# A change to a kernel

A Trainium2 kernel in Tile for eight cores. Each change is traced through the code before it is run; then its result is given, and at the end why.

## The inputs

From the reference program:

~~~python
kernel_name = 'mk_macaron_d1_jaxref_r8_55cd96'
~~~

The reference program's inputs, by name, type and shape, before any split over the cores:

~~~text
L0_attn_x: bfloat16 [8, 512, 128]
L0_attn_w_qkv: bfloat16 [3072, 128]
L0_attn_w_fproj: bfloat16 [64, 32]
L0_attn_b_fproj: bfloat16 [64]
L0_attn_w_out: bfloat16 [128, 1024]
L0_attn_b_out: bfloat16 [128]
L0_ffn_gate_w: bfloat16 [8, 128]
L0_ffn_we_gate: bfloat16 [8, 128, 128]
L0_ffn_we_up: bfloat16 [8, 128, 128]
L0_ffn_we_down: bfloat16 [8, 128, 128]
L0_ffn_ws_gate: bfloat16 [256, 128]
L0_ffn_ws_up: bfloat16 [256, 128]
L0_ffn_ws_down: bfloat16 [128, 256]
~~~

## The kernel

This version passes the check below.

~~~python
import math
from contextlib import ExitStack
import numpy as np
import concourse.bass as bass
import concourse.tile as tile
from concourse import mybir
FP32 = mybir.dt.float32
BF16 = mybir.dt.bfloat16
FP16 = mybir.dt.float16
ACT = mybir.ActivationFunctionType
ALU = mybir.AluOpType
AX = mybir.AxisListType
ENG = mybir.EngineType
T = 4
H = 16
E = 8
CAP = math.ceil(1.25 * 4096 * 2 / 8)
def input_shard_spec():
    eight = ("core_a", "core_b", "hbm")
    return {
        "L0_attn_x": (eight, None, None),
        "L0_attn_w_qkv": (eight, None),
        "L0_attn_w_out": (None, eight),
        "L0_ffn_we_gate": (eight, None, None),
        "L0_ffn_we_up": (eight, None, None),
        "L0_ffn_we_down": (eight, None, None),
    }
def _tables():
    n, d = 512, 64
    freqs = np.float32(10000.0) ** (-np.arange(0, d, 2, dtype=np.float32) / np.float32(d))
    pos = np.arange(n, dtype=np.float32)
    ang = (pos[:, None] * freqs).astype(np.float32)
    sin = np.repeat(np.sin(ang), 2, axis=-1)
    cos = np.repeat(np.cos(ang), 2, axis=-1)
    ff = np.arange(1, 17, dtype=np.float32)
    pf = (pos[:, None] * ff).astype(np.float32)
    four = np.concatenate([np.sin(pf), np.cos(pf)], axis=-1)
    perm = np.array([4 * (j % 128) + j // 128 for j in range(n)])
    cosT = np.tile(cos[perm].T, (2, 1))
    sinT = np.tile(sin[perm].T, (2, 1))
    fourT = np.concatenate([four[perm].T, np.ones((1, n))], axis=0)
    return cosT.astype(np.float16), sinT.astype(np.float16), fourT.astype(np.float16)
def kernel(tc, ins, outs):
    nc = tc.nc
    out = outs[0]
    import ml_dtypes
    x = ins["L0_attn_x"]
    groups = [list(range(8))]
    cosT, sinT, fourT = _tables()
    lt_np = np.zeros((64, 128), np.float16)
    for c in range(8):
        lt_np[8 * c : 8 * c + c] = 1.0
    rope_d = nc.inline_tensor(np.concatenate([cosT, sinT], axis=1), "rope")
    four_d = nc.inline_tensor(fourT, "four")
    lt_d = nc.inline_tensor(lt_np, "ltm")
    pid = nc.sync.partition_id()
    with ExitStack() as st:
        cp = st.enter_context(tc.tile_pool(name="const", bufs=1))
        wp = st.enter_context(tc.tile_pool(name="work", bufs=2))
        ps = st.enter_context(tc.tile_pool(name="ps", bufs=2, space=bass.MemoryType.PSUM))
        st.enter_context(
            tc.manual_schedule(engines={ENG.PE, ENG.Activation, ENG.DVE, ENG.Pool, ENG.SP})
        )
        def bankA(shape, dt=FP32, name="a"):
            return ps.tile(shape, dt, tag="A", name=name)
        def bankB(shape, dt=FP32, name="b"):
            return ps.tile(shape, dt, tag="B", name=name)
        def bankC(shape, dt=FP32, name="c"):
            return ps.tile(shape, dt, tag="C", name=name)
        mm = nc.tensor.matmul
        warm = cp.tile([128, 512], BF16, name="warm")
        nc.vector.memset(warm[:], 0.0)
        xb = cp.tile([128, T, 128], BF16, name="xb")
        nc.sync.dma_start(out=xb[:], in_=x[0, :, :].rearrange("(p t) d -> p t d", t=T))
        nc.scalar.preload_act_table_set("natural_log_exp_and_others")
        id32 = cp.tile([128, 128], FP32, name="id32_sb")
        nc.gpsimd.memset(id32[:], 0.0)
        nc.gpsimd.affine_select(
            out=id32[:], in_=id32[:], compare_op=ALU.not_equal, fill=1.0, base=0, pattern=[[-1, 128]], channel_multiplier=1
        )
        idb = cp.tile([128, 128], BF16, name="idb")
        nc.vector.tensor_copy(idb[:], id32[:])
        ident = idb[:]
        id16 = cp.tile([128, 128], FP16, name="id16")
        nc.vector.tensor_copy(id16[:], id32[:])
        ident16 = id16[:]
        ones16t = cp.tile([128, 128], FP16, name="ones16t")
        nc.vector.memset(ones16t[:], 1.0)
        ones16 = ones16t[:]
        tri = cp.tile([128, 128], FP16, name="tri_sb")
        nc.gpsimd.affine_select(
            out=tri[:], in_=ones16, compare_op=ALU.is_gt, fill=0.0, base=0, pattern=[[1, 128]], channel_multiplier=-1
        )
        tris = tri[:]
        def load_rows(name, n, eng):
            t = cp.tile([128, n, 128], BF16, name="raw_" + name)
            src = ins["L0_ffn_" + name]
            ap = src[:, :] if len(src.shape) == 2 else src[:, :, :].rearrange("e i h -> (e i) h")
            eng.dma_start(out=t[:], in_=ap.rearrange("(p n) h -> p n h", n=n))
            return t
        r_weg = load_rows("we_gate", 1, nc.sync)
        r_weu = load_rows("we_up", 1, nc.sync)
        r_wsg = load_rows("ws_gate", 2, nc.sync)
        r_wsu = load_rows("ws_up", 2, nc.sync)
        r_wed = load_rows("we_down", 1, nc.sync)
        r_wo = cp.tile([128, 128], BF16, name="raw_wo")
        nc.sync.dma_start(out=r_wo[:], in_=ins["L0_attn_w_out"][:, :])
        gw = cp.tile([8, 128], BF16, name="gw")
        nc.sync.dma_start(out=gw[:], in_=ins["L0_ffn_gate_w"][:, :])
        r_qkv = cp.tile([128, 3, 128], BF16, name="raw_qkv")
        nc.sync.dma_start(out=r_qkv[:], in_=ins["L0_attn_w_qkv"][:, :].rearrange("(n p) h -> p n h", p=128))
        r_wsd = cp.tile([128, 256], BF16, name="raw_wsd")
        nc.sync.dma_start(out=r_wsd[:], in_=ins["L0_ffn_ws_down"][:, :])
        ltc = cp.tile([8, 128], FP16, name="ltc")
        nc.sync.dma_start(out=ltc[:], in_=lt_d[bass.ds(pid * 8, 8), :])
        rope = cp.tile([128, 1024], FP16, name="rope_sb")
        nc.sync.dma_start(out=rope[:], in_=rope_d[:, :])
        four = cp.tile([33, 512], FP16, name="four_sb")
        nc.sync.dma_start(out=four[:], in_=four_d[:, :])
        wf = cp.tile([128, 33], BF16, name="wf")
        for k in range(2):
            nc.sync.dma_start(out=wf[k * 64 : (k + 1) * 64, 0:32], in_=ins["L0_attn_w_fproj"][:, :])
            nc.sync.dma_start(out=wf[k * 64 : (k + 1) * 64, 32:33], in_=ins["L0_attn_b_fproj"][:].unsqueeze(1))
        bo = cp.tile([128, 128], BF16, name="bo")
        nc.sync.dma_start(out=bo[:], in_=ins["L0_attn_b_out"][:].unsqueeze(0).to_broadcast([128, 128]))
        V = cp.tile([128, T, H, 65], BF16, name="V")
        nc.gpsimd.memset(V[:, :, :, 64:65], 1.0)
        eps = cp.tile([128, 1], FP32, name="eps")
        nc.gpsimd.memset(eps[:], 1e-5)
        def pe_warm(n):
            pw = bankB([128, 512], name="pw")
            for _ in range(n):
                mm(pw[:], warm[:, 0:128], warm[:], start=True, stop=True)
        def rsqrt(dst, var):
            n = var.shape[-1]
            ve = wp.tile([128, n], FP32, tag="ve%d" % n, bufs=4, name="ve")
            nc.scalar.activation(ve[:], var, ACT.Ln, bias=eps[:])
            nc.scalar.activation(dst, ve[:], ACT.Exp, scale=-0.5)
        class LnRouter:
            def __init__(self, srcs, name):
                self.srcs = srcs
                mv = self.mv = wp.tile([128, T, 2], FP32, tag="mv", name="mv")
                s6 = wp.tile([128, T, 6], FP32, tag="s6r", name="s6r")
                for t in range(T):
                    nc.vector.bn_stats(s6[:, t, :], srcs[t])
                for t in range(T):
                    nc.vector.bn_aggr(mv[:, t, :], s6[:, t, :])
                self.rstd = wp.tile([128, T], FP32, tag="rstd", name="rstd")
                rsqrt(self.rstd[:], mv[:, :, 1])
                self.xn = [wp.tile([128, 128], FP32, tag="xn%d" % t, name="xn") for t in range(T)]
                self.x16 = cp.tile([128, 512], FP16, name="x16_" + name)
                self.xlo = cp.tile([128, 512], FP16, name="xlo_" + name)
                self.pt = {}
            def bias(self):
                self.nb = wp.tile([128, T], FP32, tag="nb", name="nb")
                nc.vector.scalar_tensor_tensor(self.nb[:], self.mv[:, :, 0], -1.0, self.rstd[:], ALU.mult, ALU.mult)
            def norm(self, t, act=False, eng=nc.vector):
                if act:
                    nc.scalar.activation(
                        self.xn[t][:], self.srcs[t], ACT.Identity, scale=self.rstd[:, t : t + 1], bias=self.nb[:, t : t + 1]
                    )
                else:
                    eng.tensor_scalar(
                        self.xn[t][:], self.srcs[t], self.mv[:, t, 0:1], self.rstd[:, t : t + 1], ALU.subtract, ALU.mult
                    )
            def turn(self, k):
                pt = self.pt[k] = bankC([128, 2, 128], name="ptx")
                for j in range(2):
                    nc.tensor.transpose(pt[:, j, :], self.xn[2 * k + j][:], id32[:])
            def high(self, k, act=False):
                sl = slice(k * 256, (k + 1) * 256)
                flat = self.pt[k][:].rearrange("p t d -> p (t d)")
                (nc.scalar.copy if act else nc.vector.tensor_copy)(self.x16[:, sl], flat)
            def low(self, k):
                sl = slice(k * 256, (k + 1) * 256)
                flat = self.pt[k][:].rearrange("p t d -> p (t d)")
                nc.vector.tensor_tensor(self.xlo[:, sl], flat, self.x16[:, sl], ALU.subtract)
        class W:
            pass
        w = W()
        class Router:
            def __init__(self, x16, xlo, name):
                self.name = name
                pl = self.pl = bankC([128, T, 8], name="pl")
                for t in range(T):
                    sl = slice(t * 128, (t + 1) * 128)
                    mm(pl[:, t, :], x16[:, sl], w.gate[:], start=True, stop=False)
                    mm(pl[:, t, :], xlo[:, sl], w.gate[:], start=False, stop=True)
            def choose(self):
                self.choose_a()
                self.choose_b()
            def choose_a(self):
                lg = self.lg = wp.tile([128, T, 8], FP32, tag="lg", name="lg")
                nc.vector.tensor_copy(lg[:], self.pl[:])
                self.mx = mx = wp.tile([128, T, 8], FP32, tag="mx", name="mx")
                for t in range(T):
                    nc.vector.max(mx[:, t, :], lg[:, t, :])
            def choose_b(self):
                lg, mx = self.lg, self.mx
                mask = self.mask = wp.tile([128, T, 8], FP16, tag="mask", name="mask")
                nc.vector.tensor_tensor(mask[:], lg[:], mx[:, :, 1:2].to_broadcast([128, T, 8]), ALU.is_ge)
                pre = self.pre = wp.tile([128, T + 1, 8], FP16, tag="pre", name="pre")
                with nc.allow_low_precision("small integers"):
                    nc.vector.reduce_sum(pre[:, T, :], mask[:].rearrange("p t e -> p e t"), axis=AX.X)
                nc.gpsimd.memset(pre[:, 0, :], 0.0)
            def count(self):
                self.pc = bankC([1, 8], name="pc")
                mm(self.pc[:], ones16[:, 0:1], self.pre[:, T, :], start=True, stop=True)
            def share(self):
                mine = cp.tile([1, 8], FP16, name="mine_" + self.name)
                nc.vector.tensor_copy(mine[:], self.pc[:])
                every = self.every = cp.tile([8, 8], FP16, name="every_" + self.name)
                with tc.collective(replica_groups=groups, shared_outs=[every[:]], sems=1) as cc:
                    (recv,) = cc.sems
                    cc.remote_dma_broadcast_einops(every[:], mine[:], remote_sem=recv, repeat="R p f -> S (R p) f")
                    cc.wait_inc(recv, 16, acquire=[every[:]])
            def prefix(self):
                for t in range(T - 1):
                    nc.gpsimd.tensor_tensor(self.pre[:, t + 1, :], self.pre[:, t, :], self.mask[:, t, :], ALU.add)
            def weights(self):
                s12 = wp.tile([128, T, 1], FP32, tag="s12", name="s12")
                nc.vector.tensor_tensor(s12[:], self.mx[:, :, 0:1], self.mx[:, :, 1:2], ALU.add)
                z = wp.tile([128, T, 8], FP32, tag="z", name="z")
                nc.vector.scalar_tensor_tensor(
                    z[:], self.lg[:], 2.0, s12[:].to_broadcast([128, T, 8]), ALU.mult, ALU.subtract
                )
                th = self.th = wp.tile([128, T, 8], FP32, tag="th", name="th")
                nc.scalar.activation(th[:], z[:], ACT.Tanh, scale=0.5)
            def weights2(self):
                w2 = wp.tile([128, T, 8], FP32, tag="w2", name="w2")
                nc.gpsimd.tensor_scalar(w2[:], self.th[:], 0.5, 0.5, ALU.mult, ALU.add)
                self.comb = wp.tile([128, T, 8], FP32, tag="comb", name="comb")
                nc.gpsimd.tensor_tensor(self.comb[:], w2[:], self.mask[:], ALU.mult)
            def positions(self):
                pp = self.pp = bankC([128, T, 8], name="pp")
                bc = lambda a, n: a.unsqueeze(1).to_broadcast([n, T, 8])
                mm(pp[:], tris, bc(self.pre[:, T, :], 128), start=True, stop=False)
                mm(pp[:], ident16, self.pre[:, 0:T, :], start=False, stop=False)
                mm(pp[:], ltc[:], bc(self.every[:], 8), start=False, stop=True)
                self.ck = wp.tile([128, T, 8], FP32, tag="ck", name="ck")
                nc.vector.scalar_tensor_tensor(self.ck[:], pp[:], float(CAP), self.comb[:], ALU.is_lt, ALU.mult)
        gl = {}
        def glu_mm(j, x16):
            if j < 3 or j % 2 == 0:
                gu = bankA([128, 2, 512], name="gu")
                pg, pu = gu[:, 0, :], gu[:, 1, :]
            else:
                pg, pu = bankB([128, 512], name="pg")[:], bankC([128, 512], name="pu")[:]
            wg = w.sg[:, j, :] if j < 2 else wex[:, j - 2, 0, :]
            wu = w.su[:, j, :] if j < 2 else wex[:, j - 2, 1, :]
            mm(pg, wg, x16[:], start=True, stop=True)
            mm(pu, wu, x16[:], start=True, stop=True)
            gl[j] = (pg, pu)
        def glu_silu(j, pool=False):
            pg, pu = gl[j]
            sg = wp.tile([128, 512], FP16, tag="sg", bufs=4, name="sg")
            nc.scalar.activation(sg[:], pg, ACT.Silu)
            if pool:
                u = wp.tile([128, 512], FP16, tag="u", name="u")
                nc.scalar.copy(u[:], pu)
                pu = u[:]
            gl[j] = (sg, pu)
        def glu_h(j, hs, pool=False):
            sg, pu = gl[j]
            h = wp.tile([128, 512], FP16, tag="h%d" % j, bufs=1, name="h")
            (nc.gpsimd if pool else nc.vector).tensor_tensor(h[:], pu, sg[:], ALU.mult)
            hs[j] = h
        def glu(j, x16, hs, pool=False):
            glu_mm(j, x16)
            glu_silu(j, pool)
            glu_h(j, hs, pool)
        def down_mm(t, hs):
            sl = slice(t * 128, (t + 1) * 128)
            eo = [bankB([128, 4, 128], name="eo"), bankC([128, 4, 128], name="eo")]
            for e in range(8):
                mm(eo[e // 4][:, e % 4, :], hs[2 + e][:, sl], dwo[:, e, 0, :], start=True, stop=True)
            return eo
        def down_scale(t, eo, ck, act):
            sc = [wp.tile([128, 4, 128], FP16, tag="sc%d" % k, name="sc") for k in range(2)]
            for k in range(2):
                if k == 1 and act:
                    for e in range(4):
                        nc.scalar.mul(sc[1][:, e, :], eo[1][:, e, :], ck[:, t, 4 + e : 5 + e])
                else:
                    sl = slice(4 * k, 4 * k + 4)
                    nc.vector.tensor_tensor(
                        sc[k][:], eo[k][:], ck[:, t, sl].unsqueeze(2).to_broadcast([128, 4, 128]), ALU.mult
                    )
            return sc
        def down_shared(t, hs, resid):
            sl = slice(t * 128, (t + 1) * 128)
            py = bankA([128, 128], name="py")
            for j in range(2):
                mm(py[:], hs[j][:, sl], w.sd[:, j, :], start=(j == 0), stop=False)
            if resid is not None:
                mm(py[:], ident, resid, start=False, stop=False)
            return py
        def down_acc(py, sc):
            for e in range(8):
                mm(py[:], ident, sc[e // 4][:, e % 4, :], start=False, stop=(e == 7))
        w.gate = cp.tile([128, 8], BF16, name="T_gate")
        w.sg = cp.tile([128, 2, 128], BF16, name="T_sg")
        w.su = cp.tile([128, 2, 128], BF16, name="T_su")
        w.sd = cp.tile([128, 2, 128], BF16, name="T_sd")
        exmine = cp.tile([128, 2, 128], BF16, name="exmine")
        dwomine = cp.tile([128, 2, 128], BF16, name="dwomine")
        wmine = cp.tile([128, 6, 128], BF16, name="wmine")
        wex = cp.tile([128, 8, 2, 128], BF16, name="wex")
        dwo = cp.tile([128, 8, 2, 128], BF16, name="dwo")
        wall = cp.tile([128, 8, 6, 128], BF16, name="wall")
        def turn(*srcs):
            pt = bankB([128, len(srcs), 128], BF16, name="pt")
            for j, a in enumerate(srcs):
                nc.tensor.transpose(pt[:, j, :], a, ident)
            return pt
        def t_attn():
            pt = turn(*(r_qkv[:, j, :] for j in range(3)))
            nc.vector.tensor_copy(wmine[:, 0:3, :], pt[:])
            rv = wmine[:, 3:6, :].rearrange("p c (h i) -> p c h i", h=2)
            sv = wmine[:, 0:3, :].rearrange("p c (h i two) -> p c h i two", h=2, two=2)
            nc.gpsimd.tensor_scalar(rv[:, :, :, 0:32], sv[:, :, :, :, 1], -1.0, 0.0, ALU.mult, ALU.add)
            nc.gpsimd.tensor_copy(rv[:, :, :, 32:64], sv[:, :, :, :, 0])
        def share(dst, src):
            with tc.collective(replica_groups=groups, shared_outs=[dst[:]], sems=1) as cc:
                (recv,) = cc.sems
                cc.remote_dma_broadcast_einops(
                    dst[:].rearrange("p r c d -> p r (c d)"), src[:].rearrange("p c d -> p (c d)"),
                    remote_sem=recv, repeat="R p f -> S p R f",
                )
                cc.wait_inc(recv, 16, acquire=[dst[:]])
        def block(g):
            return wall[:, g // 3, g % 3, :]
        def rblock(g):
            return wall[:, g // 3, 3 + g % 3, :]
        pe_warm(5)
        pex = turn(r_weg[:, 0, :], r_weu[:, 0, :])
        nc.scalar.copy(exmine[:], pex[:])
        share(wex, exmine)
        pts = turn(r_wsg[:, 0, :], r_wsg[:, 1, :], r_wsu[:, 0, :], r_wsu[:, 1, :])
        l0 = LnRouter([xb[:, t, :] for t in range(T)], "f1")
        nc.scalar.preload_act_table(ACT.Silu)
        l0.norm(0)
        l0.norm(1)
        l0.norm(3, eng=nc.gpsimd)
        l0.norm(2)
        l0.turn(0)
        l0.turn(1)
        nc.vector.tensor_copy(w.sg[:], pts[:, 0:2, :])
        nc.scalar.copy(w.su[:], pts[:, 2:4, :])
        l0.high(0)
        l0.high(1, True)
        pdo = turn(r_wed[:, 0, :], r_wo[:])
        nc.scalar.mul(dwomine[:, 0, :], pdo[:, 0, :], 0.5)
        nc.scalar.copy(dwomine[:, 1, :], pdo[:, 1, :])
        l0.low(0)
        l0.low(1)
        x16, xlo = l0.x16, l0.xlo
        hs = {}
        glu_mm(0, x16)
        glu_silu(0)
        share(dwo, dwomine)
        pg = bankC([128, 8], BF16, name="pg")
        nc.tensor.transpose(pg[:], gw[:], ident[0:8, 0:8])
        nc.scalar.copy(w.gate[:], pg[:])
        glu_mm(1, x16)
        glu_h(0, hs)
        glu_silu(1)
        r1 = Router(x16, xlo, "f1")
        glu_mm(2, x16)
        r1.choose_a()
        glu_silu(2)
        glu_h(1, hs)
        r1.choose_b()
        glu_mm(3, x16)
        r1.count()
        glu_silu(3)
        glu_h(2, hs)
        r1.share()
        t_attn()
        share(wall, wmine)
        glu_h(3, hs)
        glu_mm(4, x16)
        glu_silu(4)
        glu_h(4, hs)
        glu_mm(5, x16)
        glu_silu(5)
        r1.weights()
        glu_h(5, hs)
        r1.prefix()
        r1.weights2()
        glu_mm(6, x16)
        glu_silu(6)
        glu_h(6, hs)
        psd = turn(*(r_wsd[:].rearrange("p (q j) -> p j q", j=2)[:, j, :] for j in range(2)))
        nc.vector.tensor_scalar(w.sd[:], psd[:], 0.5, None, ALU.mult)
        glu_mm(7, x16)
        glu_silu(7)
        glu_h(7, hs)
        glu_mm(8, x16)
        glu_silu(8)
        glu_h(8, hs)
        r1.positions()
        pf = bankB([33, 128], BF16, name="pf")
        nc.tensor.transpose(pf[:], wf[:], ident)
        wfT = cp.tile([33, 128], BF16, name="wfT")
        nc.scalar.copy(wfT[:], pf[:])
        glu_mm(9, x16)
        glu_silu(9)
        glu_h(9, hs)
        nc.scalar.preload_act_table_set("natural_log_exp_and_others")
        fenc = cp.tile([128, 512], FP16, name="fenc")
        pfe = bankA([128, 512], name="pfe")
        mm(pfe[:], wfT[:], four[:], start=True, stop=True)
        nc.scalar.copy(fenc[:], pfe[:])
        x1 = cp.tile([128, T, 128], FP32, name="x1")
        xa = cp.tile([128, T, 128], FP16, name="xa")
        xaT = cp.tile([128, 512], FP16, name="xaT")
        mv1 = cp.tile([128, T, 2], FP32, name="mv1")
        rstd1 = cp.tile([128, T], FP32, name="rstd1")
        def ln1_a(t, py):
            nc.scalar.copy(x1[:, t, :], py[:])
            s6 = wp.tile([128, 6], FP32, tag="s6", bufs=4, name="s6")
            nc.vector.bn_stats(s6[:], x1[:, t, :])
            nc.vector.bn_aggr(mv1[:, t, :], s6[:])
        def ln1_b(t, n):
            rsqrt(rstd1[:, t : t + n], mv1[:, t : t + n, 1])
            for k in range(t, t + n):
                nc.vector.tensor_scalar(
                    xa[:, k, :], x1[:, k, :], mv1[:, k, 0:1], rstd1[:, k : k + 1], ALU.subtract, ALU.mult
                )
        def ln1_c(t):
            pt = bankB([128, 128], FP16, name="ptn")
            nc.tensor.transpose(pt[:], xa[:, t, :], ident16)
            nc.scalar.copy(xaT[:, t * 128 : (t + 1) * 128], pt[:])
        pvs = {}
        def proj_v(t):
            pv = pvs[t] = bankA([128, 2, 512], name="pv")
            for k in range(2):
                for b in range(4):
                    mm(pv[:, k, b * 128 : (b + 1) * 128], xaT[:, t * 128 : (t + 1) * 128], block(16 + 4 * k + b), start=True, stop=True)
        def copy_v(t):
            nc.scalar.copy(V[:, t, :, 0:64], pvs[t][:].rearrange("p k (h d) -> p (k h) d", d=64))
        ck = r1.ck
        eo0 = down_mm(0, hs)
        eo1 = down_mm(1, hs)
        sc0 = down_scale(0, eo0, ck, False)
        py0 = down_shared(0, hs, xb[:, 0, :])
        down_acc(py0, sc0)
        sc1 = down_scale(1, eo1, ck, True)
        eo2 = down_mm(2, hs)
        py1 = down_shared(1, hs, xb[:, 1, :])
        down_acc(py1, sc1)
        sc2 = down_scale(2, eo2, ck, False)
        ln1_a(0, py0)
        eo3 = down_mm(3, hs)
        py2 = down_shared(2, hs, xb[:, 2, :])
        down_acc(py2, sc2)
        ln1_a(1, py1)
        sc3 = down_scale(3, eo3, ck, True)
        ln1_b(0, 2)
        ln1_a(2, py2)
        ln1_c(0)
        ln1_c(1)
        ln1_b(2, 1)
        py3 = down_shared(3, hs, xb[:, 3, :])
        down_acc(py3, sc3)
        ln1_a(3, py3)
        ln1_b(3, 1)
        proj_v(0)
        ln1_c(2)
        ln1_c(3)
        attnT = cp.tile([128, 8, 512], FP16, name="attnT")
        recs = cp.tile([128, H, T], FP32, name="recs")
        rot = {}
        def proj_mm(c, which):
            g = c + (8 if which == 0 else 0)
            p1 = bankB([128, 512], name="p1")
            mm(p1[:], block(g), xaT[:], start=True, stop=True)
            p2 = bankB([128, 512], name="p2")
            mm(p2[:], rblock(g), xaT[:], start=True, stop=True)
            return p1, p2
        def rope_mul(p, k):
            t = wp.tile([128, 512], FP16, tag="t%d" % k, bufs=3, name="t")
            nc.vector.tensor_tensor(t[:], p[k][:], rope[:, 512 * k : 512 * k + 512], ALU.mult)
            return t
        def proj(c, which):
            p = proj_mm(c, which)
            return rope_mul(p, 0), rope_mul(p, 1)
        def rope_f(tt, eng):
            t1f = wp.tile([128, 512], FP16, tag="t1f", bufs=3, name="t1f")
            eng.tensor_tensor(t1f[:], tt[0][:], fenc[:], ALU.add)
            return t1f, tt[1]
        def rope_add(c, which, tt, eng):
            r = wp.tile([128, 512], FP16, tag="r%d" % which, bufs=3, name="r")
            eng.tensor_tensor(r[:], tt[0][:], tt[1][:], ALU.add)
            rot[c, which] = r
        Ps = {}
        def scores(c, kt, shift=None):
            S = bankA([128, 2, 512], name="S")
            kr, qr = rot[c, 0], rot[c, 1]
            for h2 in range(2):
                rows = slice(h2 * 64, (h2 + 1) * 64)
                mm(S[:, h2, :], kr[rows, kt * 128 : (kt + 1) * 128], qr[rows, :], start=True, stop=shift is None)
                if shift is not None:
                    mm(S[:, h2, :], shift[0][:], shift[1][:, h2, :], start=False, stop=True)
            if kt == 0:
                Ps[c] = wp.tile([128, T, 2, 512], BF16, tag="P", name="P")
            return S
        def expo(c, kt, S):
            nc.scalar.activation(Ps[c][:, kt, :, :], S[:], ACT.Exp, scale=0.125)
        aos = {}
        pos = {}
        def pv(c, h2, kts=range(T)):
            hh = 2 * c + h2
            if 0 in kts:
                pos[c, h2] = bankC([128, T, 65], name="po")
            po = pos[c, h2]
            for kt in kts:
                for qt in range(T):
                    mm(
                        po[:, qt, :], Ps[c][:, kt, h2, qt * 128 : (qt + 1) * 128], V[:, kt, hh, :],
                        start=(kt == 0 and qt == 0), stop=(kt == T - 1), skip_group_check=True,
                    )
        def recip(c, h2):
            nc.vector.reciprocal(recs[:, 2 * c + h2, :], pos[c, h2][:, :, 64])
        def norm(c, h2):
            if h2 == 0:
                aos[c] = wp.tile([128, T, 128], FP16, tag="ao", name="ao")
            nc.vector.tensor_tensor(
                aos[c][:, :, h2 * 64 : (h2 + 1) * 64], pos[c, h2][:, :, 0:64],
                recs[:, 2 * c + h2, :].unsqueeze(2).to_broadcast([128, T, 64]), ALU.mult,
            )
        backs = {}
        def back_T(c):
            pt = (bankC if c < 6 else bankA)([128, T, 128], FP16, name="pt")
            for t in range(T):
                nc.tensor.transpose(pt[:, t, :], aos[c][:, t, :], ident16)
            backs[c] = pt
        def back_copy(c):
            nc.vector.tensor_copy(attnT[:, c, :], backs[c][:].rearrange("p t d -> p (t d)"))
        pyo = []
        x1b = cp.tile([128, T, 128], FP32, name="x1b")
        def out_init(k):
            pyo.append(bankB([128, 2, 128], name="pyo"))
            for t in range(2):
                mm(pyo[k][:, t, :], id32[:], x1b[:, 2 * k + t, :], start=(t == 0), stop=False, skip_group_check=True)
        def oproj(k, stop=False):
            for t in range(T):
                mm(
                    pyo[t // 2][:, t % 2, :], attnT[:, k, t * 128 : (t + 1) * 128], dwo[:, k, 1, :],
                    start=False, stop=stop, skip_group_check=True,
                )
        def row_max(c):
            kr, qr = rot[c, 0], rot[c, 1]
            nm = wp.tile([128, 2 * T], FP32, tag="nm", name="nm")
            for h2 in range(2):
                rows = slice(h2 * 64, (h2 + 1) * 64)
                for qt in range(T):
                    pm = bankC([128, 512], name="pm")
                    mm(pm[:], qr[rows, qt * 128 : (qt + 1) * 128], kr[rows, :], start=True, stop=True)
                    nc.vector.reduce_max(nm[:, T * h2 + qt : T * h2 + qt + 1], pm[:], axis=AX.X)
            nc.vector.tensor_scalar(nm[:], nm[:], -1.0, None, ALU.mult)
            pr = bankA([1, 2, 512], name="pr")
            for k in range(2 * T):
                nc.tensor.transpose(pr[:, k // T, (k % T) * 128 : (k % T + 1) * 128], nm[:, k : k + 1], id32[:])
            row = wp.tile([1, 2, 512], FP32, tag="nmr", name="nmr")
            nc.vector.tensor_copy(row[:], pr[:])
            return row
        def safe_attention():
            nc.scalar.preload_act_table_set("natural_log_exp_and_others")
            one = wp.tile([1, 128], FP32, tag="one", name="one")
            nc.vector.memset(one[:], 1.0)
            pos.clear()
            pyo.clear()
            for c in range(8):
                for which in range(2):
                    rope_add(c, which, rope_f(proj(c, which), nc.vector), nc.vector)
                row = row_max(c)
                for kt in range(T):
                    expo(c, kt, scores(c, kt, (one, row)))
                for h2 in range(2):
                    pv(c, h2)
                    recip(c, h2)
                    norm(c, h2)
                back_T(c)
                back_copy(c)
            for k in range(2):
                out_init(k)
            for k in range(8):
                oproj(k, k == 7)
        tk = proj(0, 0)
        copy_v(0)
        tk = rope_f(tk, nc.gpsimd)
        proj_v(1)
        copy_v(1)
        tq = proj(0, 1)
        rope_add(0, 0, tk, nc.vector)
        tq = rope_f(tq, nc.vector)
        rope_add(0, 1, tq, nc.vector)
        proj_v(2)
        copy_v(2)
        tk = proj(1, 0)
        proj_v(3)
        copy_v(3)
        S = scores(0, 0)
        tk = rope_f(tk, nc.gpsimd)
        rope_add(1, 0, tk, nc.gpsimd)
        nc.gpsimd.tensor_tensor(x1b[:], x1[:], bo[:].unsqueeze(1).to_broadcast([128, T, 128]), ALU.add)
        for c in range(8):
            expo(c, 0, S)
            S = scores(c, 1)
            expo(c, 1, S)
            if c == 0:
                tq = proj(1, 1)
                tq = rope_f(tq, nc.gpsimd)
            else:
                if c > 1:
                    back_T(c - 2)
                pv(c - 1, 0)
                recip(c - 1, 0)
                if c > 1:
                    back_copy(c - 2)
                norm(c - 1, 0)
            if c == 7:
                oproj(1)
            S = scores(c, 2)
            expo(c, 2, S)
            if c < 6:
                p = proj_mm(c + 2, 0)
                t1 = rope_mul(p, 0)
                if c < 7:
                    rope_add(c + 1, 1, tq, nc.vector)
                tk = (t1, rope_mul(p, 1))
                tk = rope_f(tk, nc.gpsimd)
                rope_add(c + 2, 0, tk, nc.gpsimd)
            elif c < 7:
                rope_add(c + 1, 1, tq, nc.vector)
                out_init(0)
            else:
                oproj(2)
                oproj(3)
            S = scores(c, 3)
            expo(c, 3, S)
            if c > 0:
                pv(c - 1, 1)
                recip(c - 1, 1)
                norm(c - 1, 1)
            if c < 7:
                S = scores(c + 1, 0)
            if c < 6:
                p = proj_mm(c + 2, 1)
                t1 = rope_mul(p, 0)
                tq = (t1, rope_mul(p, 1))
                tq = rope_f(tq, nc.gpsimd)
            elif c < 7:
                out_init(1)
                oproj(0)
            if c == 7:
                oproj(4)
                back_T(6)
                back_copy(6)
                pv(7, 0, (0, 1, 2))
                pv(7, 1, (0, 1, 2))
                oproj(5)
                oproj(6)
        pv(7, 0, (3,))
        recip(7, 0)
        pv(7, 1, (3,))
        recip(7, 1)
        aos[7] = wp.tile([128, T, 128], FP16, tag="ao", name="ao")
        for k in range(2):
            sl = slice(2 * k, 2 * k + 2)
            for h2 in range(2):
                nc.vector.tensor_tensor(
                    aos[7][:, sl, h2 * 64 : (h2 + 1) * 64], pos[7, h2][:, sl, 0:64],
                    recs[:, 14 + h2, sl].unsqueeze(2).to_broadcast([128, 2, 64]), ALU.mult,
                )
            pt = bankA([128, 2, 128], FP16, name="pt")
            for j in range(2):
                nc.tensor.transpose(pt[:, j, :], aos[7][:, 2 * k + j, :], ident16)
            nc.scalar.copy(attnT[:, 7, k * 256 : (k + 1) * 256], pt[:].rearrange("p t d -> p (t d)"))
            for t in range(2 * k, 2 * k + 2):
                mm(
                    pyo[k][:, t % 2, :], attnT[:, 7, t * 128 : (t + 1) * 128], dwo[:, 7, 1, :],
                    start=False, stop=True, skip_group_check=True,
                )
        clip = cp.tile([128, H * T], FP32, name="clip")
        bad = cp.tile([128, H * T], FP32, name="bad")
        badrow = cp.tile([128, 1], FP16, name="badrow")
        badmine = cp.tile([1, 1], FP16, name="badmine")
        badall = cp.tile([8, 1], FP16, name="badall")
        rflat = recs[:].rearrange("p h t -> p (h t)")
        def flag_rows():
            nc.gpsimd.tensor_scalar(clip[:], rflat, 1e-30, 1e30, ALU.max, ALU.min)
            nc.vector.tensor_tensor(bad[:], clip[:], rflat, ALU.not_equal)
            nc.vector.reduce_max(badrow[:], bad[:], axis=AX.X)
            pbad = bankC([1, 1], name="pbad")
            mm(pbad[:], badrow[:], ones16[:, 0:1], start=True, stop=True)
            nc.vector.tensor_copy(badmine[:], pbad[:])
        def flag_share():
            with tc.collective(replica_groups=groups, shared_outs=[badall[:]], sems=1) as cc:
                (recv,) = cc.sems
                cc.remote_dma_broadcast_einops(badall[:], badmine[:], remote_sem=recv, repeat="R p f -> S (R p) f")
                cc.wait_inc(recv, 16, acquire=[badall[:]])
        def ffn2(pyo, first):
            x2 = cp.tile([128, T, 128], FP32, name="x2")
            l2 = LnRouter([pyo[t // 2][:, t % 2, :] for t in range(T)], "f2")
            l2.bias()
            l2.norm(0)
            l2.norm(1)
            l2.norm(2, True)
            l2.norm(3, True)
            nc.scalar.preload_act_table(ACT.Silu)
            l2.turn(0)
            l2.turn(1)
            for k in range(2):
                l2.high(k)
            for k in range(2):
                l2.low(k)
            x16, xlo = l2.x16, l2.xlo
            hs = {}
            glu_mm(0, x16)
            glu_silu(0)
            r2 = Router(x16, xlo, "f2")
            glu_mm(1, x16)
            glu_silu(1)
            r2.choose()
            r2.count()
            glu_h(0, hs)
            r2.share()
            glu_h(1, hs)
            for k in range(2):
                nc.scalar.copy(x2[:, 2 * k : 2 * k + 2, :], pyo[k][:])
            glu(2, x16, hs)
            r2.prefix()
            r2.weights()
            if first:
                flag_rows()
                flag_share()
            glu(3, x16, hs, True)
            r2.weights2()
            glu(4, x16, hs)
            glu(5, x16, hs)
            glu(6, x16, hs, True)
            r2.positions()
            glu(7, x16, hs)
            glu(8, x16, hs)
            glu(9, x16, hs)
            ck = r2.ck
            res = [cp.tile([128, 2, 128], BF16, name="res%d" % k) for k in range(2)]
            gath = [cp.tile([128, 8, 256], BF16, name="gath%d" % k) for k in range(2)]
            def final(t, py):
                nc.vector.tensor_tensor(res[t // 2][:, t % 2, :], py[:], x2[:, t, :], ALU.add)
            def gather(k):
                with tc.collective(replica_groups=groups, shared_outs=[gath[k][:]], sems=1) as cc:
                    (recv,) = cc.sems
                    cc.remote_dma_broadcast_einops(
                        gath[k][:], res[k][:].rearrange("p t d -> p (t d)"), remote_sem=recv, repeat="R p f -> S p R f"
                    )
                    cc.wait_inc(recv, 16, acquire=[gath[k][:]])
                nc.sync.dma_start(
                    out=out[:, :, :].rearrange("r (p t) d -> p r t d", t=T)[:, :, 2 * k : 2 * k + 2, :],
                    in_=gath[k][:].rearrange("p r (t d) -> p r t d", t=2),
                )
            eo0 = down_mm(0, hs)
            eo1 = down_mm(1, hs)
            sc0 = down_scale(0, eo0, ck, False)
            py0 = down_shared(0, hs, None)
            down_acc(py0, sc0)
            sc1 = down_scale(1, eo1, ck, True)
            eo2 = down_mm(2, hs)
            py1 = down_shared(1, hs, None)
            down_acc(py1, sc1)
            final(0, py0)
            sc2 = down_scale(2, eo2, ck, False)
            final(1, py1)
            gather(0)
            eo3 = down_mm(3, hs)
            py2 = down_shared(2, hs, None)
            down_acc(py2, sc2)
            sc3 = down_scale(3, eo3, ck, True)
            final(2, py2)
            py3 = down_shared(3, hs, None)
            down_acc(py3, sc3)
            final(3, py3)
            gather(1)
            return r2
        r2 = ffn2(pyo, True)
        pflag = bankC([1, 1], name="pflag")
        mm(pflag[:], ones16[0:8, 0:1], badall[:], start=True, stop=True)
        flag = cp.tile([1, 1], mybir.dt.int32, name="flag")
        nc.vector.tensor_copy(flag[:], pflag[:])
        fv = nc.values_load(flag[0:1, 0:1], min_val=0, max_val=1 << 20)
        with tc.If(fv > 0):
            safe_attention()
            ffn2(pyo, False)
~~~

## The check

Each version is built for the chip and then run in the instruction-level simulator with its race detector on. The run must end, and the outputs must be finite and agree with the reference within bounds. A version can fail by a data race, a semaphore race, a deadlock, NaN or inf, wrong values, a read of memory that it has not written, or a refusal by the build. The simulator fills memory that was never written with NaN and refuses most reads of bytes that still belong to an earlier tile. Tile gives a tile its slot at its first write; tiles of one tag take their slots in the order in which the code first writes them, while other ready work may be reordered; a deadlock over slots is found when the kernel is built. The race detector takes semaphore waits and drains, with what follows from them, as order. Queue order serves between TensorE's matmuls and transposes, except in the row-tile case below; on another engine it does not order a compute instruction's write after an earlier compute instruction's read, whatever the distance. It also counts as data races, when nothing orders them, two engines on one PSUM bank and 32-partition quadrant, reads included; two matmuls from different row tiles of one tiling mode into one bank and quadrant; and two Pool instructions in which different Q7 cores both read or both write the same 16 partitions, the cores being counted from each operand's start partition. A wait on an engine's compute instruction covers its earlier compute instructions. Most reads of SBUF or PSUM bytes last written under another tensor's name are refused, padding included.

## Change 1, to the kernel above

~~~diff
--- before.py
+++ after.py
@@ -102,11 +102,11 @@
         r_weu = load_rows("we_up", 1, nc.sync)
         r_wsg = load_rows("ws_gate", 2, nc.sync)
         r_wsu = load_rows("ws_up", 2, nc.sync)
+        gw = cp.tile([8, 128], BF16, name="gw")
+        nc.sync.dma_start(out=gw[:], in_=ins["L0_ffn_gate_w"][:, :])
         r_wed = load_rows("we_down", 1, nc.sync)
         r_wo = cp.tile([128, 128], BF16, name="raw_wo")
         nc.sync.dma_start(out=r_wo[:], in_=ins["L0_attn_w_out"][:, :])
-        gw = cp.tile([8, 128], BF16, name="gw")
-        nc.sync.dma_start(out=gw[:], in_=ins["L0_ffn_gate_w"][:, :])
         r_qkv = cp.tile([128, 3, 128], BF16, name="raw_qkv")
         nc.sync.dma_start(out=r_qkv[:], in_=ins["L0_attn_w_qkv"][:, :].rearrange("(n p) h -> p n h", p=128))
         r_wsd = cp.tile([128, 256], BF16, name="raw_wsd")
@@ -127,8 +127,8 @@
         nc.gpsimd.memset(V[:, :, :, 64:65], 1.0)
         eps = cp.tile([128, 1], FP32, name="eps")
         nc.gpsimd.memset(eps[:], 1e-5)
+        pw = bankA([128, 512], name="pw")
         def pe_warm(n):
-            pw = bankB([128, 512], name="pw")
             for _ in range(n):
                 mm(pw[:], warm[:, 0:128], warm[:], start=True, stop=True)
         def rsqrt(dst, var):
@@ -339,49 +339,51 @@
         pts = turn(r_wsg[:, 0, :], r_wsg[:, 1, :], r_wsu[:, 0, :], r_wsu[:, 1, :])
         l0 = LnRouter([xb[:, t, :] for t in range(T)], "f1")
         nc.scalar.preload_act_table(ACT.Silu)
+        pe_warm(2)
         l0.norm(0)
         l0.norm(1)
         l0.norm(3, eng=nc.gpsimd)
         l0.norm(2)
         l0.turn(0)
+        pg = bankB([128, 8], BF16, name="pg")
+        nc.tensor.transpose(pg[:], gw[:], ident[0:8, 0:8])
         l0.turn(1)
+        pe_warm(1)
         nc.vector.tensor_copy(w.sg[:], pts[:, 0:2, :])
         nc.scalar.copy(w.su[:], pts[:, 2:4, :])
+        nc.scalar.copy(w.gate[:], pg[:])
         l0.high(0)
         l0.high(1, True)
+        l0.low(0)
+        l0.low(1)
         pdo = turn(r_wed[:, 0, :], r_wo[:])
         nc.scalar.mul(dwomine[:, 0, :], pdo[:, 0, :], 0.5)
         nc.scalar.copy(dwomine[:, 1, :], pdo[:, 1, :])
-        l0.low(0)
-        l0.low(1)
         x16, xlo = l0.x16, l0.xlo
         hs = {}
         glu_mm(0, x16)
         glu_silu(0)
-        share(dwo, dwomine)
-        pg = bankC([128, 8], BF16, name="pg")
-        nc.tensor.transpose(pg[:], gw[:], ident[0:8, 0:8])
-        nc.scalar.copy(w.gate[:], pg[:])
+        r1 = Router(x16, xlo, "f1")
         glu_mm(1, x16)
+        r1.choose_a()
         glu_h(0, hs)
         glu_silu(1)
-        r1 = Router(x16, xlo, "f1")
+        r1.choose_b()
+        share(dwo, dwomine)
         glu_mm(2, x16)
-        r1.choose_a()
+        r1.count()
         glu_silu(2)
         glu_h(1, hs)
-        r1.choose_b()
+        r1.share()
         glu_mm(3, x16)
-        r1.count()
+        t_attn()
+        share(wall, wmine)
         glu_silu(3)
         glu_h(2, hs)
-        r1.share()
-        t_attn()
-        share(wall, wmine)
+        glu_mm(4, x16)
+        glu_silu(4, True)
         glu_h(3, hs)
-        glu_mm(4, x16)
-        glu_silu(4)
-        glu_h(4, hs)
+        glu_h(4, hs, True)
         glu_mm(5, x16)
         glu_silu(5)
         r1.weights()
@@ -389,13 +391,13 @@
         r1.prefix()
         r1.weights2()
         glu_mm(6, x16)
-        glu_silu(6)
-        glu_h(6, hs)
+        glu_silu(6, True)
+        glu_h(6, hs, True)
         psd = turn(*(r_wsd[:].rearrange("p (q j) -> p j q", j=2)[:, j, :] for j in range(2)))
-        nc.vector.tensor_scalar(w.sd[:], psd[:], 0.5, None, ALU.mult)
         glu_mm(7, x16)
         glu_silu(7)
         glu_h(7, hs)
+        nc.vector.tensor_scalar(w.sd[:], psd[:], 0.5, None, ALU.mult)
         glu_mm(8, x16)
         glu_silu(8)
         glu_h(8, hs)
@@ -418,16 +420,17 @@
         mv1 = cp.tile([128, T, 2], FP32, name="mv1")
         rstd1 = cp.tile([128, T], FP32, name="rstd1")
         def ln1_a(t, py):
+            s6 = wp.tile([128, 6], FP32, tag="s6", bufs=4, name="s6")
+            nc.vector.bn_stats(s6[:], py[:])
+            nc.vector.bn_aggr(mv1[:, t, :], s6[:])
+        def ln1_r(t, n):
+            rsqrt(rstd1[:, t : t + n], mv1[:, t : t + n, 1])
+        def ln1_x(t, py):
             nc.scalar.copy(x1[:, t, :], py[:])
-            s6 = wp.tile([128, 6], FP32, tag="s6", bufs=4, name="s6")
-            nc.vector.bn_stats(s6[:], x1[:, t, :])
-            nc.vector.bn_aggr(mv1[:, t, :], s6[:])
-        def ln1_b(t, n):
-            rsqrt(rstd1[:, t : t + n], mv1[:, t : t + n, 1])
-            for k in range(t, t + n):
-                nc.vector.tensor_scalar(
-                    xa[:, k, :], x1[:, k, :], mv1[:, k, 0:1], rstd1[:, k : k + 1], ALU.subtract, ALU.mult
-                )
+        def ln1_n(k, src):
+            nc.vector.tensor_scalar(
+                xa[:, k, :], src, mv1[:, k, 0:1], rstd1[:, k : k + 1], ALU.subtract, ALU.mult
+            )
         def ln1_c(t):
             pt = bankB([128, 128], FP16, name="ptn")
             nc.tensor.transpose(pt[:], xa[:, t, :], ident16)
@@ -450,25 +453,34 @@
         eo2 = down_mm(2, hs)
         py1 = down_shared(1, hs, xb[:, 1, :])
         down_acc(py1, sc1)
+        ln1_a(0, py0)
+        ln1_x(0, py0)
         sc2 = down_scale(2, eo2, ck, False)
-        ln1_a(0, py0)
+        ln1_a(1, py1)
+        ln1_x(1, py1)
         eo3 = down_mm(3, hs)
         py2 = down_shared(2, hs, xb[:, 2, :])
         down_acc(py2, sc2)
-        ln1_a(1, py1)
+        ln1_r(0, 2)
         sc3 = down_scale(3, eo3, ck, True)
-        ln1_b(0, 2)
+        ln1_n(0, x1[:, 0, :])
+        ln1_n(1, x1[:, 1, :])
         ln1_a(2, py2)
+        ln1_r(2, 1)
+        ln1_x(2, py2)
+        py3 = down_shared(3, hs, xb[:, 3, :])
+        down_acc(py3, sc3)
         ln1_c(0)
         ln1_c(1)
-        ln1_b(2, 1)
-        py3 = down_shared(3, hs, xb[:, 3, :])
-        down_acc(py3, sc3)
+        ln1_n(2, x1[:, 2, :])
         ln1_a(3, py3)
-        ln1_b(3, 1)
+        ln1_r(3, 1)
+        ln1_n(3, py3[:])
         proj_v(0)
+        proj_v(1)
         ln1_c(2)
         ln1_c(3)
+        ln1_x(3, py3)
         attnT = cp.tile([128, 8, 512], FP16, name="attnT")
         recs = cp.tile([128, H, T], FP32, name="recs")
         rot = {}
@@ -591,7 +603,6 @@
         tk = proj(0, 0)
         copy_v(0)
         tk = rope_f(tk, nc.gpsimd)
-        proj_v(1)
         copy_v(1)
         tq = proj(0, 1)
         rope_add(0, 0, tk, nc.vector)
~~~

### Trace

**Step 1. Hunks in order.**
- The `gw` DMA moves ahead of `r_wed` and `r_wo` on the sync queue.
- `pw` becomes one outer tile of tag A (2 slots, each two banks because of the [128,2,512] FP32 tiles). It leaves tag B.
- `pe_warm(2)` and `pe_warm(1)` are added. The gate transpose `pg` moves from tag C to B, between the two turns. `low(0)`, `low(1)` move before `pdo`.
- Router, `choose_a`, `choose_b`, `count`, `share`, `t_attn` and `share(wall)` move earlier relative to the glu blocks. `share(dwo)` moves later.
- Glu 4 and 6 send their product to Pool through tile `u`.
- The `w.sd` scaling moves after `glu_h(7)`.
- LN1 is split into `ln1_a` (stats from PSUM), `ln1_r`, `ln1_x` (copy to `x1`) and `ln1_n`.
- `proj_v(1)` moves up, directly behind `proj_v(0)`, before `ln1_c(2)`, `ln1_c(3)` and a last `ln1_x(3, py3)`.

**Step 2. `gw`.** Is it written before the transpose reads it? `nc.sync.dma_start(out=gw[:], ...)` still precedes every use, under the same name. Tile supplies the wait. This closes on that line.

**Step 3. `pw` in tag A.** The first write is in `pe_warm(5)`, so `pw` takes A0. The later calls write the same tile with `start=True` from TensorE only, at the same 128x128 position, and nothing reads it. `gu0` takes A1. `gu1` takes A0 after `pe_warm(1)`, which is earlier on the same PE queue. `warm` was memset before. No cycle arises, and the matmul order on PE covers the writes.

**Step 4. Tag B early.** `pex` B0, `pts` B1, `pg` B0, `pdo` B1. `pg` needs `nc.scalar.copy(exmine[:], pex[:])`, earlier on ACT. `pdo` needs the reads of `pts` into `w.sg` and `w.su`, both written above it. `pg` is BF16 like its input `gw`, and [8,128] becomes [128,8]. `w.gate` is filled before Router uses it.

**Step 5. Tag C early.** `ptx` 0 in C0, `ptx` 1 in C1, `pl` in C0, `pc` in C1, `pu` of glu 3 in C0. `pl` needs `high(0)` and `low(0)`, both issued before Router. `pc` needs `high(1)` and `low(1)`, issued too. `pu3` needs the `lg` copy in `choose_a`, which stands before `glu_mm(2)`. Every release has its reader ahead of the request.

**Step 6. Tag A in the glu part.** `gu2` (A1) needs `glu_silu(0)` and `glu_h(0)`: both are before it. `gu4` (A0) needs `glu_silu(1)` and `glu_h(1)`: both are before it. `gu6` (A1) needs the reads of `gu2`, `glu_silu(2)` and `glu_h(2)`, before it. `gu8` (A0) needs the two ACT reads of `gu4`. These hold.

**Step 7. Pool products.** May Pool read the operands? With `pool=True`, `glu_silu` executes `nc.scalar.copy(u[:], pu)`, and `gl[j] = (sg, pu)` then holds SBUF `u`. Pool never touches PSUM. `u` has two slots, used by 4 and 6. `sg` has four slots; the sg of glu 8 reuses the one of glu 4, which needs Pool's `glu_h(4)`. Does Pool depend on silu 8? Before that product it has only shares, whose inputs are `dwomine`, `mine` and `wmine`, none derived from glu 8. The collective order wex, dwo, every, wall is unchanged and equal on all cores. No cycle.

**Step 8. `w.sd` late.** `psd` sits in B1 (`pg3` B0, t_attn's `pt` B1, `pg5` B0, `psd` B1, `pg7` B0). `glu_mm(7)` takes B0, released by `glu_silu(5)`. `pf` can take B0 after `glu_silu(7)`, which is written before `pf`. The first reader of `w.sd` is `down_shared(0)`, later still.

**Step 9. LN1 values and banks.** `bn_stats(s6[:], py[:])` on DVE and `nc.scalar.copy(x1[:, t, :], py[:])` on ACT read one bank. The PSUM page of the Trainium skill counts two reading engines on one bank and quadrant as a collision, but Tile serialises same-bank pairs of two engines. `ln1_n(0)`, `(1)` and `(2)` read `x1` slices written by an earlier `ln1_x`. `ln1_n(3, py3[:])` has one PSUM tensor input, which is legal. Values match the old arithmetic.

**Step 10. Tag A around the projection.** Continuing: `gu8` A0, `pfe` A1, `py0` A0, `py1` A1, `py2` A0, `py3` A1, `pv0` A0, `pv1` A1. `py2` needs `ln1_a(0)` and `ln1_x(0)`: both precede it. `py3` needs `ln1_a(1)` and `ln1_x(1)`: both precede it. `pv0` needs the readers of `py2`, namely `ln1_a(2, py2)` and `ln1_x(2, py2)`: both precede it.

`pv1` is the question: who still reads `py3`? The readers are `ln1_a(3, py3)`, `ln1_n(3, py3[:])` and `ln1_x(3, py3)`. The written order is:

`proj_v(0)`, `proj_v(1)`, `ln1_c(2)`, `ln1_c(3)`, `ln1_x(3, py3)`.

The third reader stands after the request. Could `pv1` use the other slot instead? That holds `pv0`, whose reader is `copy_v(0)`, written later, after `proj(0, 0)`. So neither A slot is free until ACT gets further.

**Step 11. Can ACT get further?** `manual_schedule` names PE, Activation, DVE, Pool and SP, so each engine follows the written order. On ACT the sequence after `ln1_r(3, 1)` is the copy in `ln1_c(2)`, the copy in `ln1_c(3)`, then `ln1_x(3)`. The copy in `ln1_c(2)` reads `pt`, produced by `nc.tensor.transpose(pt[:], xa[:, t, :], ident16)`. On PE that transpose is queued behind all eight matmuls of `proj_v(1)`.

- PE: the first matmul of `proj_v(1)` waits for the release of `py3`, hence for ACT's `ln1_x(3)`.
- ACT: `ln1_x(3)` waits behind the copy of `ln1_c(2)`.
- That copy waits for PE's transpose, behind `proj_v(1)`.

The cycle closes. The written order holds on PE too under `manual_schedule`, so the transpose does not overtake. In the old code `ln1_a(3)` held the only reads chain of `py3`, before `proj_v(0)`, and `proj_v(1)` came after `copy_v(0)`.

**Step 12. Remaining places.** `x1b` on Pool reads `x1` well after `ln1_x(3)`, and `xa` slices are all written before their transposes. Removing the later `proj_v(1)` leaves `copy_v(1)` with its `pvs[1]`. Nothing else disagrees.

**Step 13. Weighing.** The value changes and the Pool products hold. The slot cycle in tag A between `proj_v(1)` and `ln1_x(3, py3)` depends on no timing or data. The one escape would be a scheduler that hoists the ACT copy of `py3` above the `ln1_c` copies, which the manual order on Activation excludes. The forecast is a deadlock over slots, found when the kernel is built.

Verdict before the run: it deadlocks (chance of passing: 5 in 100).

### Result

The version deadlocked.

~~~text
concourse.bass_interp.DeadlockException: Deadlock detected!
Tile pv_551 (needed by I-552, InstMatmult from kernel.py::443) is waiting for a slot of tag 'A' of pool 'ps' (bufs=2); all of that tag's slots are held by pv_542, py_516.
If the tiles on a line above must be live at the same time, raise bufs= for their tag or give some of them another tag.
Core 0, ins I-553, InstMatmult from kernel.py::443 deadlocked waiting for instruction I-552, InstMatmult from kernel.py::443 to start in instruction I-553
Core 0, ins I-554, InstMatmult from kernel.py::443 deadlocked waiting for instruction I-552, InstMatmult from kernel.py::443 to start in instruction I-554
Core 0, ins I-556, InstMatmult from kernel.py::443 deadlocked waiting for instruction I-552, InstMatmult from kernels/tile_own_b
~~~

## Trying a fix

Steps 10 and 11 found this: `pv_551` is the tile of `proj_v(1)`, `pv_542` that of `proj_v(0)`, `py_516` is `py3`. A repair must put `ln1_x(3, py3)` before both `ln1_c` calls on Activation; moving it there keeps the two projections adjacent.

~~~diff
--- before.py
+++ after.py
@@ -478,8 +478,8 @@
         ln1_n(3, py3[:])
         proj_v(0)
+        ln1_x(3, py3)
         proj_v(1)
         ln1_c(2)
         ln1_c(3)
-        ln1_x(3, py3)
         attnT = cp.tile([128, 8, 512], FP16, name="attnT")
         recs = cp.tile([128, H, T], FP32, name="recs")
~~~

After `ln1_r(3, 1)` Activation copies `py3` next, needing only the finished sum and the DVE reads before it, so `py_516` is released without any PE work behind `proj_v(1)`. No tile or byte is added, and later tag A requests have their `copy_v` ahead. The remaining risk is a second fault that the build stop hid, in the moved router or the Pool products; the order and operands there look sound. Chance of passing: 88 in 100.

The patched version passed the check.

The run confirms that freeing `py3` before `proj_v(1)` removes the slot cycle; the patched version was not run on a chip. "A repair must put `ln1_x(3, py3)` before both `ln1_c` calls" is too strong: moving `proj_v(1)` behind `ln1_x(3, py3)` would also break the cycle. The patch cures the fault, giving up only the late place of that `x1` copy, now ahead of both `ln1_c` copies.

## Why change 1 failed

The rule: a slot is free only after its tile's last access, read or write, and where no other slot of the tag can come free, that access must not wait, through its inputs or, under `manual_schedule`, its own engine's order, for work behind the request. The slot wait comes from the message, the order from the code under `manual_schedule`. Before the change, the ACT copy in `ln1_a(3, py3)` stood before `proj_v(0)`, and `proj_v(1)` followed `copy_v(0)`.

On a chip. The build stops while the instructions are being ordered, so no program exists and nothing reaches a chip.

The trace in hindsight. The forecast was right. Steps 10 and 11 decided it.

Step 7 is false in "Before that product it has only shares, whose inputs are `dwomine`, `mine` and `wmine`". Pool also has the early memsets and `affine_select`, `l0.norm(3, eng=nc.gpsimd)`, the `pre` memset of `choose_b`, `t_attn`'s two operations on `wmine`, and the share of `exmine`. None needs glu 8, so its conclusion stands by the code.

Step 13 is too narrow in "The one escape": hoisting `copy_v(0)` on Activation, or the two `ln1_c` transposes on PE above `proj_v(1)`, would also open the cycle. The manual order excludes these too, so the forecast is unaffected.

The patched version keeps the Pool products, the early Router, the split LN1 and the early `proj_v(1)`, and passes; for the check this settles the doubts of steps 3 to 9.

To carry over. When a tile's reader is moved later, or a new tile of the same tag is requested earlier, in a manually scheduled kernel, list every reader of the tile being replaced and check that none waits, through its inputs or behind earlier work on its own engine, for work that stands behind the request on the requesting engine.
